# A change to a kernel

A Trainium2 kernel in raw Bass. Each change is traced through the code before it is run; then its result is given, and at the end why.

## The inputs

From the reference program:

~~~python
kernel_name = 'mk_decoder_postln_d1_seqx_r4_445c36'
~~~

The reference program's inputs, by name, type and shape:

~~~text
x: float32 [4, 512, 512]
ctx_1024: float32 [4, 512, 256]
L0_attn_log_decay: float32 [16]
L0_attn_Wq: float32 [512, 512]
L0_attn_Wk: float32 [512, 512]
L0_attn_Wv: float32 [512, 512]
L0_attn_Wo: float32 [512, 512]
L0_attn_Wg1: float32 [512, 32]
L0_attn_Wg2: float32 [32, 512]
L0_attn_norm_w: float32 [512]
L0_xattn_Wq: float32 [128, 256]
L0_xattn_bq: float32 [128]
L0_xattn_Wk: float32 [128, 256]
L0_xattn_bk: float32 [128]
L0_ffn_gate_w: float32 [512, 1536]
L0_ffn_up_w: float32 [512, 1536]
L0_ffn_down_w: float32 [1536, 512]
L0_ffn_gate_scale: float32 [1536]
L0_ffn_up_scale: float32 [1536]
L0_ffn_down_scale: float32 [512]
~~~

## The kernel

This version passes the check below. Parts that the changes do not touch are left out, as marked.

~~~python
from contextlib import ExitStack
import concourse.bass as bass
from concourse import mybir
F32 = mybir.dt.float32
F32R = mybir.dt.float32r
F16 = mybir.dt.float16
BF16 = mybir.dt.bfloat16
U32 = mybir.dt.uint32
I32 = mybir.dt.int32
ALU = mybir.AluOpType
ACT = mybir.ActivationFunctionType
AX_X = mybir.AxisListType.X
P = 128
B, N, D = 4, 512, 512
H, HD = 16, 32
C = N // P
K = D // P
G = K
J = P // HD
CTX = 256
KC = CTX // P
FF = 1536
FT = FF // P
EPS = 1e-5
X2_SCALE = 1024.0
# ... lines 26 to 32 stand in the diff
def f32v(ap):
    return ap.bitcast(F32)
def build(nc, x, ctx_in, ld, wq, wk, wv, wo, wg1, wg2, nw, xwq, xbq, xwk, xbk,
          gate_w, up_w, down_w, gate_s, up_s, down_s, out):
    x_t = x.rearrange("b (t p) d -> (b t) p d", p=P)
    out_t = out.rearrange("b (t p) d -> (b t) p d", p=P)
    x1_dram = nc.dram_tensor("x1_scratch", (B * C, P, D), F32, kind="Internal").ap()
# ... lines 40 to 43 left out
    with ExitStack() as top:
        def sem(name):
            return top.enter_context(nc.semaphore(name))
        def sb(name, shape, dt=F32, stack=top):
            return stack.enter_context(nc.sbuf_tensor(name, shape, dt))
        bank = [top.enter_context(nc.psum_tensor(f"bank{i}", [P, 512], F32)) for i in range(8)]
        ident = sb("ident", [P, P])
        wgu = sb("wgu", [P, 2, K, FF], F16)
        wdn = sb("wdn", [P, FT, D], BF16)
        neg_half = sb("neg_half", [P, H])
        eps_tile = sb("eps_tile", [P, 1])
        ones = sb("ones", [P, 1], BF16)
        one = sb("one", [P, 1])
        half = sb("half", [P, FT])
        with ExitStack() as ph:
# ... lines 59 to 65 stand in the diff
            xt_lo = s1("xt_lo", [P, K, N], F32R)
            qt_hi = s1("qt_hi", [P, N], F32R)
# ... lines 68 to 71 left out
            probs = s1("probs", [P, C, J, P])
# ... lines 73 to 75 left out
            kn = s1("kn", [P, C - 1, P])
# ... lines 77 to 81 left out
            state = s1("state", [P, C - 1, HD])
            decay = s1("decay", [P, G, J, P])
            qdec = s1("qdec", [P, G, P])
            kdec_t = s1("kdec_t", [P, H])
            head_rows = s1("head_rows", [P, J])
# ... lines 87 to 108 stand in the diff
            wq_raw = wdn[:, 4:12, :].rearrange("p f d -> p (f d)").bitcast(F32).rearrange("p (k d) -> p k d", k=K)
# ... lines 110 to 117 stand in the diff
            ramp = qd[:, 0, 1, :]
            wq_loaded, wk_loaded, wv_loaded, wo_loaded = (
                sem("wq_loaded"), sem("wk_loaded"), sem("wv_loaded"), sem("wo_loaded"))
            small_loaded = sem("small_loaded")
            g1raw_loaded, g2raw_loaded, ld_loaded = sem("g1raw_loaded"), sem("g2raw_loaded"), sem("ld_loaded")
            const_done, iota_done, tables_done, masks_exp = (
                sem("const_done"), sem("iota_done"), sem("tables_done"), sem("masks_exp"))
            masks_done, ramps_done, wo_scaled = sem("masks_done"), sem("ramps_done"), sem("wo_scaled")
# ... lines 126 to 135 stand in the diff
            pa_ps, xt_done, xth_done, qkv_done = sem("pa_ps"), sem("xt_done"), sem("xth_done"), sem("qkv_done")
            b5_ps, b5_done, g1h_done = sem("b5_ps"), sem("b5_done"), sem("g1h_done")
# ... lines 138 to 144 stand in the diff
                sem("mv_ready"), sem("var_ready"), sem("rstd_ready"), sem("x1_ready"))
            V0 = C + 2
            def pa_use(name, i):
                if name == "v":
                    return V0 + i
                return (C if i == 0 else V0 + C + 2 * (i - 1)) + (name == "k")
            def pa_result(b, n):
                return PA_USES * (b + 1) + n + 1
            def xt_read(b, t):
                return C * b + t + 1
# ... lines 155 to 164 stand in the diff
                return B5_USES * b + n + 1
            def b5_free(b, n):
                return B5_USES * b + n + 1
            def b5_read(b, n):
# ... lines 169 to 222 stand in the diff
                for st in first_batch_start():
                    stage(*st)
                with eng.Fori(0, B - 1) as i:
                    for st in heads(i, i + 1) + outputs_and_values(i, i + 1):
                        stage(*st)
                for st in last_batch():
                    if st[0] == "X":
                        x_stage(0, st[1:])
# ... lines 231 to 245 stand in the diff
        with ExitStack() as ph:
            def s2(name, shape, dt=F32):
# ... lines 248 to 328 left out
            def pipeline(eng, x_stage, inner_tile, down_tile):
                with eng.Fori(0, B - 1) as i:
                    schedule(x_stage, inner_tile, down_tile, i, i + 1)
# ... lines 332 to 349 stand in the diff
                def loop():
                    sp.wait_ge(x1_ready, B * C)
# ... lines 352 to 358 stand in the diff
                        for t in range(C):
                            sp.wait_ge(xp_done, xp_read(i, XM + t))
                            sp.dma_start(x1n[:, t, :], x1_dram[(i + 1) * C + t]).then_inc(x1_loaded[t], 16)
                        for t in range(C):
                            store(i, t)
                    for t in range(C):
# ... lines 365 to 371 stand in the diff
                    nc.gpsimd.tensor_tensor(ve[:, t:t + 1], mv[:, t, 1:2], eps_tile[:], ALU.add
                                            ).then_inc(ve_sem, 1)
                    pool.wait_ge(ve_sem, n)
                    nc.gpsimd.tensor_tensor(rstd[:, t:t + 1], ve[:, t:t + 1], neg_half[:, 0:1], ALU.pow
                                            ).then_inc(rstd_sem, 1)
                def x_stage(b, st):
                    if st[0] == "weights":
                        pool.sem_inc(flo_done, 2)
# ... lines 380 to 407 left out
            def scalar_phase2(act):
                def high(b, n, dst, src, **kw):
                    act.wait_ge(xp_ps, xp_result(b, n))
                    nc.scalar.activation(dst, src, **kw).then_inc(xhi_done, 1)
                def blocks(b, n):
                    return xp(b, n)[:].rearrange("p (k c) -> p k c", k=K)
                def x_stage(b, st):
                    if st[0] == "weights":
                        act.wait_ge(xw_ps, 1)
                        for i in range(2):
                            nc.scalar.activation(xw_hi[:, i, :, :],
                                                 bank[0][:, i * CTX:(i + 1) * CTX].rearrange("p (k c) -> p k c", k=KC),
# ... lines 420 to 425 stand in the diff
                    elif st[0] == "scales":
# ... lines 427 to 568 left out
            def vector_phase2(dve):
# ... lines 570 to 614 left out
                def x_stage(b, st):
                    if st[0] == "weights":
# ... lines 617 to 622 left out
                        for i in range(2):
                            src = bank[0][:, i * CTX:(i + 1) * CTX].rearrange("p (k c) -> p k c", k=KC)
# ... lines 625 to 628 left out
                        dve.drain().then_inc(xw_done, 2)
                        dve.wait_ge(sc_loaded, 32)
                        nc.vector.tensor_scalar(tanh_scale[:], gs[:], 0.5 / X2_SCALE, None, ALU.mult
# ... lines 632 to 634 left out
                    elif st[0] == "scales":
# ... lines 636 to 641 stand in the diff
                    elif st[0] == "ctx":
                        for k in range(KC):
                            low(b, CT + k, ct_lo[:, k, :], f32v(ct_hi[:, k, :]), xp(b, CT + k)[:])
                    elif st[0] == "qk":
# ... lines 646 to 723 left out
        with nc.Block() as block:
            @block.sync
# ... lines 726 to 736 stand in the diff
                for r in range(4):
                    sp.dma_start(g1raw[:, :, r * HD:(r + 1) * HD], wg1.rearrange("(k p) c -> p k c", p=P)
                                  ).then_inc(g1raw_loaded, 16)
                    sp.dma_start(g2raw[r * HD:(r + 1) * HD, :], wg2).then_inc(g2raw_loaded, 16)
                sp.dma_start(wo_raw, wo.rearrange("(k p) n -> p k n", p=P)).then_inc(wo_loaded, 16)
                def load_raw(b, r):
                    n = b * PREP + r
                    if r < 6:
                        src = (gate_t, up_t)[r // 3][b, :, (r % 3) * 512:(r % 3 + 1) * 512]
                    else:
# ... lines 747 to 788 stand in the diff
            @block.gpsimd
            def _(pool):
                def set_up(part):
                    if part == 0:
                        nc.gpsimd.memset(ident[:], 0.0).then_inc(ident_zero, 1)
# ... lines 794 to 807 left out
                            nc.gpsimd.tensor_tensor(w_lo["wv"][:, k, :], wv_raw[:, k, :], f32v(w_hi["wv"][:, k, :]),
                                                    ALU.subtract).then_inc(wlo_done, 1)
# ... lines 810 to 827 left out
                            nc.gpsimd.tensor_tensor(w_lo["wo"][:, k, :], wo_raw[:, k, :], f32v(w_hi["wo"][:, k, :]),
                                                    ALU.subtract).then_inc(wlo_done, 1)
                def stage(name, b, *a):
# ... lines 831 to 844 left out
                    elif name == "q_decay":
# ... lines 846 to 849 left out
                        if isinstance(b, int) and g == 0:
                            pool.wait_ge(tables_done, 1)
                        pool.wait_ge(qkv_done, qkv_read(b, pa_use("q", g)))
                        nc.gpsimd.tensor_tensor(
                            qd[:, g % 2, :, :], qf[:, P:N].rearrange("p (c s) -> p c s", c=C - 1),
# ... lines 855 to 869 stand in the diff
            def _(act):
# ... lines 871 to 890 left out
                def stage(name, b, *a):
# ... lines 892 to 941 left out
                    elif name == "k_turned":
# ... lines 943 to 946 left out
                        for j in range(J):
                            h = a[0] * J + j
                            r = slice(j * HD, (j + 1) * HD)
                            mm = nc.scalar.activation(kn[:, :, r], turned[:, :, r], ACT.Identity,
                                                      scale=kdec_t[:, h:h + 1])
                        mm.then_inc(b5_done, 1)
                    elif name == "gate":
                        act.wait_ge(b5_ps, b5_result(b, b5_use("gate", a[0])))
# ... lines 955 to 961 stand in the diff
                        act.wait_ge(bc_ps, n)
                        nc.scalar.activation(rs_wide[:].rearrange("p c (j e) -> p (c j) e", j=J),
                                             rs[:, g, :].unsqueeze(2).to_broadcast([P, C * J, HD]), ACT.Copy
                                             ).then_inc(rs_wide_done, 1)
# ... lines 966 to 972 stand in the diff
                run(act, stage, *scalar_phase2(act))
            @block.tensor
            def _(pe):
                pe.sem_inc(pa_ps, PA_USES)
                pe.sem_inc(wo_ps, 1)
# ... lines 978 to 984 stand in the diff
                        pe.wait_ge(b5_done, b5_read(b, b5_use("state", g)))
                    span = slice(c * P, (c + 1) * P)
                    for j in range(J):
                        cols = slice((g * J + j) * HD, (g * J + j + 1) * HD)
                        mm = nc.tensor.matmul(bank[4][j * HD:(j + 1) * HD, span], v[:, c, cols], probs[:, c, j, :],
                                              start=(c == 0), stop=(c == 0), skip_group_check=True)
                    if c >= 1:
                        for j in range(J):
                            r = slice(j * HD, (j + 1) * HD)
                            mm = nc.tensor.matmul(bank[4][r, span], state[r, c - 1, :], qd[r, g % 2, c - 1, :],
                                                  start=False, stop=True, skip_group_check=True)
                    mm.then_inc(pv_done, 1)
                def stage(name, b, *a):
                    first_batch = isinstance(b, int) and b == 0
                    if name == "x":
# ... lines 1000 to 1019 stand in the diff
                        n = pa_use(name, g)
                        if name == "q" and g == 0:
                            pe.wait_ge(xt_done, xt_read(b, C - 1))
                        if first_batch and g == 0:
# ... lines 1024 to 1026 left out
                        for k in range(K):
                            for i, (wt, xt) in enumerate(((w_hi, xt_hi), (w_hi, xt_lo), (w_lo, xt_hi))):
                                mm = nc.tensor.matmul(bank[n % 2][:], wt["w" + name][:, k, g * P:(g + 1) * P],
# ... lines 1030 to 1039 left out
                                mm = nc.tensor.matmul(bank[n % 2][:], xt[:, k, t * P:(t + 1) * P], wt["wv"][:, k, :],
                                                      start=(k + i == 0), stop=(k == K - 1 and i == 2))
# ... lines 1042 to 1069 left out
                    elif name == "k_turned":
                        g = a[0]
                        pe.wait_ge(qkv_done, qkv_read(b, pa_use("k", g)))
                        pe.wait_ge(b5_done, b5_free(b, b5_use("kn", g)))
                        for c in range(C - 1):
                            mm = nc.tensor.transpose(bank[5][:, c * P:(c + 1) * P], kf[:, c * P:(c + 1) * P], ident[:])
                        mm.then_inc(b5_ps, 1)
                    elif name == "state":
# ... lines 1078 to 1084 stand in the diff
                                mm = nc.tensor.matmul(bank[5][j * HD:(j + 1) * HD, c * HD:(c + 1) * HD],
                                                      kn[:, c, j * HD:(j + 1) * HD], v[:, c, cols],
                                                      start=True, stop=True)
                        mm.then_inc(b5_ps, 1)
                    elif name == "gate":
                        g = a[0]
                        pe.wait_ge(b5_done, b5_free(b, b5_use("gate", g)))
                        nc.tensor.matmul(bank[5][:], wg2_st[:, g * P:(g + 1) * P], g1_st[:], start=True, stop=True
                                         ).then_inc(b5_ps, 1)
                    elif name == "tables":
                        pe.wait_ge(head_rows_step, 1 + J)
# ... lines 1096 to 1121 stand in the diff
                            for i, (ot, wt) in enumerate(((ot_hi, w_hi), (ot_hi, w_lo), (ot_lo, w_hi))):
                                mm = nc.tensor.matmul(bank[6 + c % 2][:], ot[:, c % 2, k, :], wt["wo"][:, k, :],
                                                      start=(k + i == 0), stop=(k == K - 1 and i == 2))
                        mm.then_inc(wo_ps, 1)
                run(pe, stage, *tensor_phase2(pe))
            @block.vector
            def _(dve):
# ... lines 1129 to 1135 left out
                def set_up(part):
                    if part == 0:
                        dve.sem_inc(b5_done, 1)
# ... lines 1139 to 1146 stand in the diff
                            nc.vector.memset(head_rows[j * HD:(j + 1) * HD, j:j + 1], 1.0).then_inc(head_rows_step, 1)
                        dve.wait_ge(iota_done, 3)
# ... lines 1149 to 1156 left out
                    elif part == 2:
# ... lines 1158 to 1161 left out
                        nc.vector.tensor_copy(wg1_b[:, :, q], g1raw[:, :, q]).then_inc(wg_hi_done, 1)
                        dve.wait_ge(g2raw_loaded, 64)
                        nc.vector.tensor_copy(wg2_st[:], g2raw).then_inc(wg_hi_done, 1)
                        dve.wait_ge(small_loaded, 16)
                        dve.wait_ge(wo_loaded, 16)
                        for k in range(K):
                            nc.vector.tensor_scalar(wo_raw[:, k, :], wo_raw[:, k, :], nw_p[:, k:k + 1],
# ... lines 1169 to 1175 stand in the diff
                        set_up(a[0])
                        return
                    if name == "prep":
                        r = a[0]
                        n = b * PREP + r + 1
                        dve.wait_ge(prep_done, n if r == 0 else n - 1)
                        dve.wait_ge(raw_loaded[r % 2], 16 * (b * (PREP // 2 + (r + 1) % 2) + r // 2 + 1))
# ... lines 1183 to 1216 left out
                    elif name == "state":
# ... lines 1218 to 1221 left out
                        for c in range(1, C - 1):
                            dve.wait_ge(state_step, 2 * m + c)
                            nc.vector.scalar_tensor_tensor(
                                out=state[:, c, :], in0=state[:, c - 1, :], scalar=qdec[:, g, P - 1:P],
                                in1=bank[5][:, c * HD:(c + 1) * HD], op0=ALU.mult, op1=ALU.add
                                ).then_inc((state_step, b5_done)[c // (C - 2)], 1)
                    elif name == "gated":
                        g = a[0]
                        if g == 0:
                            dve.wait_ge(wlo_done, 2 * K + 2)
                        dve.wait_ge(b5_done, b5_read(b, b5_use("gate", g)))
                        dve.wait_ge(pv_done, C * (b * G + g + 1))
                        nc.vector.scalar_tensor_tensor(out=og[:, g, :], in0=gt[:].rearrange("p c s -> p (c s)"),
                                                       scalar=1.0, in1=bank[4][:], op0=ALU.add, op1=ALU.mult
# ... lines 1236 to 1249 stand in the diff
                        dve.wait_ge(oth_done, b * C + c + 1)
                        nc.vector.tensor_tensor(ot_lo[:, c % 2, :, :], og[:, :, c * P:(c + 1) * P],
                                                f32v(ot_hi[:, c % 2, :, :]), ALU.subtract).then_inc(ot_done, 1)
# ... lines 1253 to 1268 stand in the diff
_INS = ['x', 'ctx_1024', 'L0_attn_log_decay', 'L0_attn_Wq', 'L0_attn_Wk', 'L0_attn_Wv', 'L0_attn_Wo',
        'L0_attn_Wg1', 'L0_attn_Wg2', 'L0_attn_norm_w', 'L0_xattn_Wq', 'L0_xattn_bq', 'L0_xattn_Wk',
        'L0_xattn_bk', 'L0_ffn_gate_w', 'L0_ffn_up_w', 'L0_ffn_down_w', 'L0_ffn_gate_scale',
        'L0_ffn_up_scale', 'L0_ffn_down_scale']
def kernel(**inputs):
# ... lines 1274 to 1279 left out
    for name in _INS:
        a = _np.ascontiguousarray(inputs[name])
        arrays[f"in_{name}_dram"] = a
        args.append(nc.dram_tensor(f"in_{name}_dram", a.shape, _mybir.dt.from_np(a.dtype), kind="ExternalInput").ap())
    args.append(nc.dram_tensor("out_0_dram", (B, N, D), _mybir.dt.float32, kind="ExternalOutput").ap())
# ... lines 1285 to 1287 left out
~~~

## The check

Each version is built for the chip and then run in the instruction-level simulator with its race detector on. The run must end, and the outputs must be finite and agree with the reference within bounds. A version can fail by a data race, a semaphore race, a deadlock, NaN or inf, wrong values, a read of memory that it has not written, or a refusal by the build. The simulator fills memory that was never written with NaN and refuses most reads of bytes that still belong to an earlier tile.

## Change 1, to the kernel above

~~~diff
--- before.py
+++ after.py
@@ -26,7 +26,7 @@
 FUSE_TOP = 2.0 ** 15
 GROUP_SCALE = HD * 4.0
 PA_USES = C + C + 2 * G
-B5_USES = 1 + 4 * G
+B5_USES = 1 + 3 * G
 XP_USES = 24
 PREP = 9
 QKV_USES = C + 2 * G
@@ -59,7 +59,7 @@
             def s1(name, shape, dt=F32):
                 return sb(name, shape, dt, ph)
             w_hi, w_lo = {}, {}
-            for w in ("wq", "wk", "wv"):
+            for w in ("wv", "wq", "wk"):
                 w_hi[w] = s1(f"{w}_hi", [P, K, D], F32R)
                 w_lo[w] = s1(f"{w}_lo", [P, K, D], F32R)
             xt_hi = s1("xt_hi", [P, K, N], F32R)
@@ -87,22 +87,21 @@
             ramp_p = s1("ramp_p", [P, 1])
             ramp_pi = s1("ramp_pi", [P, 1], I32)
             raw = s1("raw", [P, 2, 512])
-            xin = s1("xin", [P, 2, D])
+            magic = s1("magic", [P, 2, 512])
             rs_wide = s1("rs_wide", [P, C, P])
             w_hi["wo"] = s1("wo_hi", [P, K, D], F32R)
             w_lo["wo"] = s1("wo_lo", [P, K, D], F32R)
             og = s1("og", [P, G, N])
             ot_hi = s1("ot_hi", [P, 2, K, P], F32R)
             ot_lo = s1("ot_lo", [P, 2, K, P], F32R)
-            y = s1("y", [P, 2, D])
+            xy = s1("xy", [P, C, D])
             osq = s1("osq", [P, C, P])
-            magic = s1("magic", [P, 2, 512])
             ss_e = s1("ss_e", [P, G, C * J])
             rs = s1("rs", [P, G, C * J])
             bst = s1("bst", [P, 6])
-            mv = s1("mv", [P, 2])
-            var_e = s1("var_e", [P, 1])
-            rstd = s1("rstd", [P, 1])
+            mv = s1("mv", [P, C, 2])
+            var_e = s1("var_e", [P, C])
+            rstd = s1("rstd", [P, C])
             ldb = s1("ldb", [P, H])
             ldp = s1("ldp", [P, G])
             nw_p = s1("nw_p", [P, K])
@@ -110,8 +109,8 @@
             wk_raw = v[:]
             wv_raw = probs[:].rearrange("p c j n -> p c (j n)")
             wo_raw = og[:]
-            g1raw = y[:, 0, :].rearrange("p (k m) -> p k m", k=K)
-            g2raw = y[:, 1, :]
+            g1raw = raw[:, 0, :].rearrange("p (k m) -> p k m", k=K)
+            g2raw = raw[:, 1, :]
             diff_i = osq[:, 0, :].bitcast(I32)
             diff = osq[:, 1, :]
             ramp_i = qd[:, 0, 0, :].bitcast(I32)
@@ -126,10 +125,9 @@
             wqk_hi_done, wqk_lo_done, wvo_hi_done, wg_hi_done, wlo_done = (
                 sem("wqk_hi_done"), sem("wqk_lo_done"), sem("wvo_hi_done"), sem("wg_hi_done"), sem("wlo_done"))
             ident_zero, head_rows_step, wg1_zero = sem("ident_zero"), sem("head_rows_step"), sem("wg1_zero")
-            xin_loaded = [sem(f"xin{i}_loaded") for i in range(2)]
-            x23_loaded = [sem(f"x{2 + i}_loaded") for i in range(2)]
-            y_loaded = [sem(f"y{i}_loaded") for i in range(2)]
-            x1_stored = [sem(f"x1_{i}_stored") for i in range(2)]
+            x_loaded = [sem(f"x{t}_loaded") for t in range(C)]
+            y_loaded = [sem(f"y{t}_loaded") for t in range(C)]
+            x1_stored = [sem(f"x1_{t}_stored") for t in range(C)]
             raw_loaded = [sem(f"raw{i}_loaded") for i in range(2)]
             magic_exp, magic_ready, raw_added, prep_done = (
                 sem("magic_exp"), sem("magic_ready"), sem("raw_added"), sem("prep_done"))
@@ -138,7 +136,7 @@
             qhi_done, q_split, khi_done, k_split = sem("qhi_done"), sem("q_split"), sem("khi_done"), sem("k_split")
             qd_ready = sem("qd_ready")
             sc_ps, probs_done, pv_done, og_done = sem("sc_ps"), sem("probs_done"), sem("pv_done"), sem("og_done")
-            state_step, sq_ready = sem("state_step"), sem("sq_ready")
+            state_step, sq_ready, ss_ps, ss_done = sem("state_step"), sem("sq_ready"), sem("ss_ps"), sem("ss_done")
             rs_ready, rs_wide_done, bc_ps, bc_done = sem("rs_ready"), sem("rs_wide_done"), sem("bc_ps"), sem("bc_done")
             oth_done, ot_done, wo_ps, y_done = sem("oth_done"), sem("ot_done"), sem("wo_ps"), sem("y_done")
             mv_ready, var_ready, rstd_ready, x1_ready = (
@@ -155,10 +153,9 @@
             def qkv_read(b, n):
                 return QKV_USES * b + n - C + 1
             SC_BANK = (2, 3, 6, 7)
-            B5_ORDER = [("g1", 0), ("kn", 0), ("state", 0), ("gate", 0)]
+            B5_ORDER = [("kn", 0), ("g1", 0), ("state", 0), ("gate", 0)]
             for g in range(1, G):
-                B5_ORDER += [("kn", g), ("state", g), ("ss", g - 1), ("gate", g)]
-            B5_ORDER.append(("ss", G - 1))
+                B5_ORDER += [("kn", g), ("state", g), ("gate", g)]
             def b5_use(name, g):
                 return B5_ORDER.index((name, g))
             def b5_result(b, n):
@@ -169,54 +166,62 @@
                 return 1 + B5_USES * b + n + 1
             def heads(b, nb):
                 st = []
-                for g in range(G - 1):
-                    st += [("q", b, g + 1), ("scores", b, g), ("q_decay", b, g + 1), ("probs", b, g), ("state", b, g),
-                           ("q_split", b, g + 1)]
-                    if g >= 1:
-                        st.append(("prep", b, 2 * g))
-                    st.append(("k", b, g + 1))
+                for g in range(G):
+                    later = (b, g + 1) if g < G - 1 else (nb, 0)
+                    scores = [("scores", b, g)]
+                    if g >= 2:
+                        scores.append(("heads_back", b, g - 2))
+                    scores.append(("probs", b, g))
+                    if g == G - 1 and nb is None:
+                        return st
+                    q = [("q",) + later]
+                    st += q + scores if g == 0 else scores + q
+                    st.append(("q_decay",) + later)
                     if g >= 1:
                         st.append(("ss", b, g - 1))
-                    st += [("values", b, g, 0), ("values", b, g, 1), ("k_split", b, g + 1), ("gate", b, g),
-                           ("values", b, g, 2), ("values", b, g, 3), ("gated", b, g), ("k_turned", b, g + 1)]
-                    if g == G - 2 and nb is not None:
-                        st += [("x", nb, 0), ("x", nb, 1)]
-                    st.append(("prep", b, 2 * g + 1))
-                g = G - 1
-                if nb is not None:
-                    st += [("scores", b, g), ("probs", b, g), ("x", nb, 2), ("state", b, g), ("x", nb, 3),
-                           ("ss", b, g - 1), ("gate", b, g), ("values", b, g, 0), ("values", b, g, 1),
-                           ("values", b, g, 2), ("values", b, g, 3), ("prep", b, 2 * g), ("gated", b, g),
-                           ("heads_back", b, 0), ("heads_back", b, 1), ("q", nb, 0), ("q_decay", nb, 0),
-                           ("q_split", nb, 0), ("ss", b, g), ("k", nb, 0), ("heads_back", b, 2), ("k_split", nb, 0),
-                           ("prep", b, 2 * g + 1)]
+                    st += [("q_split",) + later, ("state", b, g)]
+                    if g in (1, 3):
+                        st.append(("prep", b, (2, 5)[g // 2]))
+                    st.append(("k",) + later)
+                    for c in range(C):
+                        if g == G - 2 and nb is not None:
+                            st.append(("x", nb, c))
+                        st.append(("values", b, g, c))
+                        if c == 0:
+                            st.append(("k_split",) + later)
+                        if c == 1:
+                            st.append(("gate", b, g))
+                    st.append(("gated", b, g))
+                    if g >= 1:
+                        st.append(("wide", b, g - 1))
+                    st += [("k_turned",) + later, ("prep", b, (1, 3, 4, 6)[g])]
                 return st
             def outputs_and_values(b, nb):
                 g = G - 1
-                return [("g1", nb), ("v", nb, 0), ("heads_back", b, g), ("ot", b, 0), ("ot", b, 1), ("v", nb, 1),
-                        ("out", b, 0), ("v", nb, 2), ("prep", b, PREP - 1), ("ot", b, 2), ("out", b, 1), ("v", nb, 3),
-                        ("ot", b, 3), ("out", b, 2), ("k_turned", nb, 0), ("prep", nb, 0), ("out", b, 3), ("end", b)]
+                return [("g1", nb), ("ss", b, g), ("v", nb, 0), ("heads_back", b, g - 1), ("prep", b, 7),
+                        ("v", nb, 1), ("wide", b, g), ("heads_back", b, g), ("ot", b, 0), ("ot", b, 1),
+                        ("v", nb, 2), ("out", b, 0), ("prep", b, 8), ("ot", b, 2), ("v", nb, 3), ("out", b, 1),
+                        ("ot", b, 3), ("out", b, 2), ("prep", nb, 0), ("out", b, 3), ("end", b)]
             def first_batch_start():
                 return [("setup", 0, 0), ("x", 0, 0), ("x", 0, 1), ("x", 0, 2), ("x", 0, 3), ("setup", 0, 1),
                         ("masks", 0, 0), ("masks", 0, 1), ("masks", 0, 2), ("masks", 0, 3),
                         ("q", 0, 0), ("q_decay", 0, 0), ("q_split", 0, 0), ("k", 0, 0),
                         ("k_split", 0, 0), ("setup", 0, 2), ("v", 0, 0), ("prep", 0, 0), ("v", 0, 1), ("v", 0, 2),
-                        ("v", 0, 3), ("wo", 0), ("g1", 0), ("k_turned", 0, 0), ("tables", 0)]
+                        ("v", 0, 3), ("wo", 0), ("k_turned", 0, 0), ("g1", 0), ("tables", 0)]
             def last_batch():
                 b, g = B - 1, G - 1
                 st = heads(b, None)
                 loads = st.index(("k", b, g)) + 1
-                return st[:loads] + [("X", "loads")] + st[loads:] + [
-                    ("scores", b, g), ("probs", b, g), ("prep", b, 2 * g), ("state", b, g), ("X", "weights"),
-                    ("ss", b, g - 1), ("gate", b, g), ("X", "ctx"), ("values", b, g, 0), ("values", b, g, 1),
-                    ("values", b, g, 2), ("values", b, g, 3), ("gated", b, g), ("X", "qk"), ("ss", b, g),
-                    ("prep", b, 2 * g + 1), ("X", "en", 0, 1), ("heads_back", b, 0), ("heads_back", b, 1),
-                    ("X", "x1t", 0, 1), ("X", "en", 2, 3), ("heads_back", b, 2), ("heads_back", b, 3),
-                    ("prep", b, 2 * g + 2), ("X", "x1t", 2, 3),
+                return [("X", "first loads")] + st[:loads] + [("X", "loads")] + st[loads:] + [
+                    ("X", "weights"), ("prep", b, 5), ("ss", b, g - 1), ("state", b, g), ("X", "ctx"), ("gate", b, g),
+                    ("values", b, g, 0), ("values", b, g, 1), ("values", b, g, 2), ("values", b, g, 3),
+                    ("X", "qk"), ("gated", b, g), ("wide", b, g - 1), ("prep", b, 6), ("X", "en", 0, 1), ("ss", b, g),
+                    ("prep", b, 7), ("X", "x1t", 0, 1), ("heads_back", b, g - 1), ("X", "en", 2, 3), ("wide", b, g),
+                    ("prep", b, 8), ("X", "x1t", 2, 3), ("heads_back", b, g),
                     ("X", "at", 0, 1), ("ot", b, 0), ("ot", b, 1), ("X", "at", 2, 3), ("out", b, 0),
-                    ("X", "squares", 0),
-                    ("X", "xm", 0), ("out", b, 1), ("ot", b, 2), ("X", "squares", 1),
-                    ("X", "xm", 1), ("out", b, 2), ("ot", b, 3), ("X", "squares", 2),
+                    ("X", "squares", 0), ("ot", b, 2),
+                    ("X", "xm", 0), ("out", b, 1), ("ot", b, 3), ("X", "squares", 1),
+                    ("X", "xm", 1), ("out", b, 2), ("X", "squares", 2),
                     ("X", "squares", 3), ("X", "xm", 2), ("out", b, 3), ("end", b),
                     ("X", "xm", 3), ("X", "x2t", 0, 1), ("X", "norms"), ("X", "x2t", 2, 3), ("X", "scales")]
             def run(eng, stage, x_stage, inner_tile, down_tile):
@@ -231,15 +236,17 @@
                     else:
                         stage(*st)
                 pipeline(eng, x_stage, inner_tile, down_tile)
-            def run_loads(sp, stage, first_loads, loop):
+            def run_loads(sp, stage, first_loads, later_loads, loop):
                 for st in first_batch_start():
                     stage(*st)
                 with sp.Fori(0, B - 1) as i:
                     for st in heads(i, i + 1) + outputs_and_values(i, i + 1):
                         stage(*st)
                 for st in last_batch():
-                    if st == ("X", "loads"):
+                    if st == ("X", "first loads"):
                         first_loads()
+                    elif st == ("X", "loads"):
+                        later_loads()
                     elif st[0] != "X":
                         stage(*st)
                 loop()
@@ -332,18 +339,19 @@
                 schedule(x_stage, inner_tile, down_tile, B - 1, None)
             def sync_phase2(sp):
                 def first_loads():
-                    sp.wait_ge(pa_ps, PA_USES * (B + 1))
+                    sp.wait_ge(pa_ps, pa_result(B - 1, pa_use("v", C - 1)))
                     sp.dma_start(xw_raw[:, 0, :], xwq).then_inc(xw_loaded, 16)
                     sp.dma_start(xw_raw[:, 1, :], xwk).then_inc(xw_loaded, 16)
                     sp.dma_start(cn[:], ctx_t[0]).then_inc(cn_loaded, 16)
-                    for s in x1_stored:
-                        sp.wait_ge(s, 16 + 32)
-                    for t in range(C):
-                        sp.dma_start(x1n[:, t, :], x1_dram[t]).then_inc(x1_loaded[t], 16)
                     sp.dma_start(xb[:, 0:1], xbq.rearrange("(p a) -> p a", a=1)).then_inc(xb_loaded, 16)
                     sp.dma_start(xb[:, 1:2], xbk.rearrange("(p a) -> p a", a=1)).then_inc(xb_loaded, 16)
                     sp.dma_start(gs[:], gate_s.rearrange("(f p) -> p f", p=P), allow_slow_non_contiguous=True).then_inc(sc_loaded, 16)
                     sp.dma_start(us[:], up_s.rearrange("(f p) -> p f", p=P), allow_slow_non_contiguous=True).then_inc(sc_loaded, 16)
+                def later_loads():
+                    sp.wait_ge(pa_ps, PA_USES * (B + 1))
+                    for t in range(C):
+                        sp.wait_ge(x1_stored[t], 16 + 16)
+                        sp.dma_start(x1n[:, t, :], x1_dram[t]).then_inc(x1_loaded[t], 16)
                 def store(i, t):
                     sp.wait_ge(out_ready, i * C + t + 1)
                     sp.dma_start(out_t[i * C + t], y3[:, t, :]).then_inc(out_stored[t], 16)
@@ -352,7 +360,7 @@
                     sp.dma_start(down_b[:], down_s.rearrange("(a n) -> a n", a=1).to_broadcast([P, D])
                                  ).then_inc(down_loaded, 16)
                     for s in x1_stored:
-                        sp.wait_ge(s, 16 + 16 * B * C // 2)
+                        sp.wait_ge(s, 16 + 16 * B)
                     with sp.Fori(0, B - 1) as i:
                         sp.wait_ge(xp_ps, xp_result(i, CT + KC - 1))
                         sp.dma_start(cn[:], ctx_t[i + 1]).then_inc(cn_loaded, 16)
@@ -365,7 +373,7 @@
                         store(B - 1, t)
                     for t in range(C):
                         sp.wait_ge(out_stored[t], 16 * (B + 1))
-                return first_loads, loop
+                return first_loads, later_loads, loop
             def gpsimd_phase2(pool):
                 def rstd_op(mv, ve, rstd, t, mv_sem, ve_sem, rstd_sem, n):
                     pool.wait_ge(mv_sem, n)
@@ -420,6 +428,7 @@
                                                  ACT.Copy, scale=(-1.0, 1.0)[i]).then_inc(xwh_done, 1)
                     elif st[0] == "squares":
                         act.wait_ge(og_done, 1 + B * G)
+                        act.wait_ge(prep_done, 1 + B * PREP)
                         for n in range(SQ_ACT + 10 * st[1] // 4, SQ_ACT + 10 * (st[1] + 1) // 4):
                             dst, w = sq_piece(n)
                             nc.scalar.activation(dst, w, ACT.Square).then_inc(sq_act, 1)
@@ -636,6 +645,7 @@
                         finish_scales()
                     elif st[0] == "squares":
                         dve.wait_ge(og_done, 1 + B * G)
+                        dve.wait_ge(prep_done, 1 + B * PREP)
                         for n in range(SQ_DVE + 10 * st[1] // 4, SQ_DVE + 10 * (st[1] + 1) // 4):
                             dst, w = sq_piece(n)
                             nc.vector.tensor_tensor(dst, w, w, ALU.mult).then_inc(sq_dve, 1)
@@ -726,11 +736,12 @@
             def _(sp):
                 sp.dma_start(wq_raw, wq.rearrange("(k p) n -> p k n", p=P)).then_inc(wq_loaded, 16)
                 def load_x(b, t):
-                    sp.dma_start(xin[:, t % 2, :], x_t[b * C + t]).then_inc(xin_loaded[t % 2], 16)
-                for t in range(2):
-                    load_x(0, t)
-                for t in range(2):
-                    sp.dma_start(raw[:, t, :], x_t[2 + t]).then_inc(x23_loaded[t], 16)
+                    sp.wait_ge(x1_stored[t], 16 * b)
+                    sp.dma_start(xy[:, t, :], x_t[b * C + t]).then_inc(x_loaded[t], 16)
+                def load_y(b, t):
+                    sp.dma_start(xy[:, t, :], x_t[b * C + t]).then_inc(y_loaded[t], 16)
+                for t in range(C):
+                    sp.dma_start(xy[:, t, :], x_t[t]).then_inc(x_loaded[t], 16)
                 sp.dma_start(wk_raw, wk.rearrange("(k p) n -> p k n", p=P)).then_inc(wk_loaded, 16)
                 sp.dma_start(nw_p[:], nw.rearrange("(k p) -> p k", p=P), allow_slow_non_contiguous=True
                               ).then_inc(small_loaded, 16)
@@ -747,42 +758,35 @@
                         src = down_t[b * 3 + (r - 6)]
                     sp.wait_ge(prep_done, n + 1 if r == 0 else n)
                     sp.dma_start(raw[:, r % 2, :], src).then_inc(raw_loaded[r % 2], 16)
-                def load_y(b, c):
-                    sp.wait_ge(x1_stored[c % 2], 32 * b + 16 * (c // 2) + 16)
-                    sp.dma_start(y[:, c % 2, :], x_t[b * C + c]).then_inc(y_loaded[c % 2], 16)
                 def store_x1(b, c):
                     sp.wait_ge(x1_ready, b * C + c + 1)
-                    sp.dma_start(x1_dram[b * C + c], y[:, c % 2, :]).then_inc(x1_stored[c % 2], 16)
+                    sp.dma_start(x1_dram[b * C + c], xy[:, c, :]).then_inc(x1_stored[c], 16)
                 def stage(name, b, *a):
                     if name == "x":
                         t = a[0]
-                        if isinstance(b, int):
-                            if t == 3:
-                                sp.wait_ge(pa_ps, pa_result(b, 3))
-                                load_raw(b, 0)
-                                load_raw(b, 1)
-                        elif t < 2:
-                            sp.wait_ge(pa_ps, pa_result(b, t))
-                            load_x(b, t + 2)
+                        sp.wait_ge(pa_ps, pa_result(b, t))
+                        if not isinstance(b, int):
+                            load_y(b - 1, t)
+                    elif name == "setup" and a[0] == 2:
+                        sp.wait_ge(wlo_done, K + 2)
+                        load_raw(b, 0)
+                        load_raw(b, 1)
                     elif name == "prep":
                         if a[0] + 2 < PREP:
                             load_raw(b, a[0] + 2)
                         elif a[0] == PREP - 1 and not isinstance(b, int):
                             load_raw(b + 1, 0)
                             load_raw(b + 1, 1)
-                    elif name == "scores" and a[0] == 0:
+                    elif name == "scores" and a[0] == 1:
                         if not isinstance(b, int):
-                            for t in range(2):
-                                sp.wait_ge(pa_ps, pa_result(b, t + 2))
+                            for t in range(C):
                                 load_x(b + 1, t)
-                    elif name == "scores" and a[0] == G - 1:
-                        sp.wait_ge(wlo_done, K + 2)
-                        load_y(b, 0)
-                        load_y(b, 1)
+                        else:
+                            for t in range(C):
+                                sp.wait_ge(x1_stored[t], 16 * B)
+                                load_y(b, t)
                     elif name == "out" and a[0] >= 1:
                         store_x1(b, a[0] - 1)
-                        if a[0] + 1 < C:
-                            load_y(b, a[0] + 1)
                     elif name == "end":
                         store_x1(b, C - 1)
                 run_loads(sp, stage, *sync_phase2(sp))
@@ -855,15 +859,16 @@
                             qdec[:, g, :].unsqueeze(1).to_broadcast([P, C - 1, P]), ALU.mult).then_inc(qd_ready, 1)
                     elif name == "ss":
                         g = a[0]
-                        pool.wait_ge(b5_done, b5_read(b, b5_use("ss", g)))
+                        pool.wait_ge(ss_done, b * G + g + 1)
                         nc.gpsimd.tensor_tensor(rs[:, g, :], ss_e[:, g, :], neg_half[:], ALU.pow).then_inc(rs_ready, 1)
                     elif name == "out":
-                        n = b * C + a[0] + 1
+                        c = a[0]
+                        n = b * C + c + 1
                         pool.wait_ge(mv_ready, n)
-                        nc.gpsimd.tensor_tensor(var_e[:], mv[:, 1:2], eps_tile[:], ALU.add
+                        nc.gpsimd.tensor_tensor(var_e[:, c:c + 1], mv[:, c, 1:2], eps_tile[:], ALU.add
                                                 ).then_inc(var_ready, 1)
                         pool.wait_ge(var_ready, n)
-                        nc.gpsimd.tensor_tensor(rstd[:], var_e[:], neg_half[:, 0:1], ALU.pow
+                        nc.gpsimd.tensor_tensor(rstd[:, c:c + 1], var_e[:, c:c + 1], neg_half[:, 0:1], ALU.pow
                                                 ).then_inc(rstd_ready, 1)
                 run(pool, stage, *gpsimd_phase2(pool))
             @block.scalar
@@ -955,7 +960,7 @@
                         act.wait_ge(og_done, b * G + a[0] + 1)
                         nc.scalar.activation(gt[:], bank[5][:].rearrange("p (c d) -> p c d", c=C), ACT.Tanh, scale=0.5
                                              ).then_inc(b5_done, 1)
-                    elif name == "heads_back":
+                    elif name == "wide":
                         g = a[0]
                         n = b * G + g + 1
                         act.wait_ge(rs_ready, n)
@@ -966,7 +971,7 @@
                     elif name == "ot":
                         c = a[0]
                         if c == 0:
-                            act.wait_ge(bc_done, G * (b + 1))
+                            act.wait_ge(bc_done, 1 + G * (b + 1))
                         act.wait_ge(wo_ps, 1 + b * C + max(c - 1, 0))
                         nc.scalar.activation(ot_hi[:, c % 2, :, :], og[:, :, c * P:(c + 1) * P], ACT.Copy
                                              ).then_inc(oth_done, 1)
@@ -978,7 +983,10 @@
                 pe.sem_inc(bc_ps, 1)
                 def values(b, g, c):
                     if c == 0:
-                        pe.wait_ge(og_done, b * G + g + 1)
+                        if g == 0:
+                            pe.wait_ge(bc_done, 1 + b * G)
+                        else:
+                            pe.wait_ge(ss_done, b * G + g)
                         pe.wait_ge(probs_done, 1 + J * (b * G + g + 1))
                     if c == 1:
                         pe.wait_ge(qd_ready, b * G + g + 1)
@@ -1000,20 +1008,14 @@
                         t = a[0]
                         if first_batch and t == 0:
                             pe.wait_ge(const_done, 1)
-                        src = xin
-                        if first_batch and t >= 2:
-                            src = raw
-                            pe.wait_ge(x23_loaded[t % 2], 16)
-                            pe.sem_inc(xin_loaded[t % 2], 16)
-                        else:
-                            pe.wait_ge(xin_loaded[t % 2], 32 * b + 16 * (t // 2 + 1))
+                        pe.wait_ge(x_loaded[t], 16 * (b + 1))
                         if t >= 2:
                             pe.wait_ge(xt_done, xt_read(b, t - 2))
                         elif not first_batch:
                             pe.wait_ge(qkv_done, QKV_USES * b + t - 1)
                         for k in range(K):
                             mm = nc.tensor.transpose(bank[t % 2][:, k * P:(k + 1) * P],
-                                                     src[:, t % 2, k * P:(k + 1) * P], ident[:])
+                                                     xy[:, t, k * P:(k + 1) * P], ident[:])
                         mm.then_inc(pa_ps, 1)
                     elif name in ("q", "k"):
                         g = a[0]
@@ -1078,7 +1080,7 @@
                         g = a[0]
                         if g == 0:
                             pe.wait_ge(qkv_done, qkv_read(b, V0 + C - 1))
-                        pe.wait_ge(b5_done, b5_read(b, b5_use("kn", g)))
+                        pe.wait_ge(b5_done, b5_free(b, b5_use("state", g)))
                         for c in range(C - 1):
                             for j in range(J):
                                 cols = slice((g * J + j) * HD, (g * J + j + 1) * HD)
@@ -1096,26 +1098,31 @@
                     elif name == "ss":
                         g = a[0]
                         pe.wait_ge(sq_ready, b * G + g + 1)
-                        pe.wait_ge(b5_done, b5_free(b, b5_use("ss", g)))
+                        if g in (1, 2):
+                            pe.wait_ge(bc_done, 1 + b * G + g)
                         for c in range(C):
-                            mm = nc.tensor.matmul(bank[5][:, c * J:(c + 1) * J], osq[:, c, :], head_rows[:],
+                            mm = nc.tensor.matmul(bank[4][:, c * J:(c + 1) * J], osq[:, c, :], head_rows[:],
                                                   start=True, stop=True)
-                        mm.then_inc(b5_ps, 1)
+                        mm.then_inc(ss_ps, 1)
                     elif name == "heads_back":
                         g = a[0]
-                        n = b * G + g + 1
-                        pe.wait_ge(rs_wide_done, n)
-                        pe.wait_ge(probs_done, 1 + J * G * (b + 1))
-                        if g >= 2:
-                            pe.wait_ge(bc_done, n - 2)
+                        pe.wait_ge(rs_wide_done, b * G + g + 1)
+                        if g < 2:
+                            pe.wait_ge(og_done, 1 + b * G + g + 2)
+                        elif g == 2:
+                            pe.wait_ge(ss_done, G * (b + 1))
+                        else:
+                            pe.wait_ge(bc_done, 1 + b * G + g)
                         for c in range(C):
-                            mm = nc.tensor.transpose(bank[2 + g % 2][:, c * P:(c + 1) * P], rs_wide[:, c, :], ident[:])
+                            mm = nc.tensor.transpose(bank[4][:, c * P:(c + 1) * P], rs_wide[:, c, :], ident[:])
                         mm.then_inc(bc_ps, 1)
                     elif name == "out":
                         c = a[0]
                         if first_batch or not isinstance(b, int):
                             pe.wait_ge(wlo_done, 2 * K + 2)
                         pe.wait_ge(ot_done, b * C + c + 1)
+                        if c == 0:
+                            pe.wait_ge(probs_done, 1 + J * G * (b + 1))
                         if c >= 2:
                             pe.wait_ge(y_done, 1 + b * C + c - 1)
                         for k in range(K):
@@ -1139,8 +1146,9 @@
                         dve.sem_inc(probs_done, 1)
                         dve.sem_inc(y_done, 1)
                         dve.sem_inc(og_done, 1)
-                        dve.sem_inc(x1_stored[0], 16)
-                        dve.sem_inc(x1_stored[1], 16)
+                        dve.sem_inc(bc_done, 1)
+                        for t in range(C):
+                            dve.sem_inc(x1_stored[t], 16)
                         nc.vector.memset(head_rows[:], 0.0).then_inc(head_rows_step, 1)
                         dve.wait_ge(head_rows_step, 1)
                         for j in range(J):
@@ -1169,7 +1177,7 @@
                                                     GROUP_SCALE ** 0.5 / 2, ALU.mult, ALU.mult).then_inc(wo_scaled, 1)
                 def x1(b, c):
                     dve.wait_ge(rstd_ready, b * C + c + 1)
-                    nc.vector.tensor_scalar(y[:, c % 2, :], y[:, c % 2, :], mv[:, 0:1], rstd[:],
+                    nc.vector.tensor_scalar(xy[:, c, :], xy[:, c, :], mv[:, c, 0:1], rstd[:, c:c + 1],
                                             ALU.subtract, ALU.mult).then_inc(x1_ready, 1)
                 def stage(name, b, *a):
                     if name == "setup":
@@ -1236,14 +1244,13 @@
                                                        ).then_inc(og_done, 1)
                     elif name == "ss":
                         g = a[0]
-                        n = b5_use("ss", g)
-                        dve.wait_ge(b5_ps, b5_result(b, n))
-                        nc.vector.tensor_scalar(ss_e[:, g, :], bank[5][:, 0:C * J], EPS * GROUP_SCALE, None, ALU.add
-                                                ).then_inc(b5_done, 1)
+                        dve.wait_ge(ss_ps, b * G + g + 1)
+                        nc.vector.tensor_scalar(ss_e[:, g, :], bank[4][:, 0:C * J], EPS * GROUP_SCALE, None, ALU.add
+                                                ).then_inc(ss_done, 1)
                     elif name == "heads_back":
                         g = a[0]
                         dve.wait_ge(bc_ps, 1 + b * G + g + 1)
-                        nc.vector.tensor_tensor(og[:, g, :], og[:, g, :], bank[2 + g % 2][:], ALU.mult
+                        nc.vector.tensor_tensor(og[:, g, :], og[:, g, :], bank[4][:], ALU.mult
                                                 ).then_inc(bc_done, 1)
                     elif name == "ot":
                         c = a[0]
@@ -1253,16 +1260,16 @@
                     elif name == "out":
                         c = a[0]
                         n = b * C + c + 1
+                        dve.wait_ge(wo_ps, 1 + n)
+                        dve.wait_ge(y_loaded[c], 16 * (b + 1))
+                        nc.vector.tensor_tensor(xy[:, c, :], bank[6 + c % 2][:], xy[:, c, :], ALU.add
+                                                ).then_inc(y_done, 1)
+                        dve.wait_ge(y_done, 1 + n)
+                        nc.vector.bn_stats(bst[:], xy[:, c, :])
+                        dve.drain()
+                        nc.vector.bn_aggr(mv[:, c, :], bst[:]).then_inc(mv_ready, 1)
                         if c >= 1:
                             x1(b, c - 1)
-                        dve.wait_ge(wo_ps, 1 + n)
-                        dve.wait_ge(y_loaded[c % 2], 32 * b + 16 * (c // 2 + 1))
-                        nc.vector.tensor_tensor(y[:, c % 2, :], bank[6 + c % 2][:], y[:, c % 2, :], ALU.add
-                                                ).then_inc(y_done, 1)
-                        dve.wait_ge(y_done, 1 + n)
-                        nc.vector.bn_stats(bst[:], y[:, c % 2, :])
-                        dve.drain()
-                        nc.vector.bn_aggr(mv[:], bst[:]).then_inc(mv_ready, 1)
                     elif name == "end":
                         x1(b, C - 1)
                 run(dve, stage, *vector_phase2(dve))
~~~

### Trace

**Step 1, inventory.**
- B5_USES goes from 17 to 13, and B5_ORDER drops `ss` and starts with kn0, g1.
- Weight tiles are allocated wv, wq, wk. `magic` moves next to `raw`. `xin` and `y` become `xy [P,C,D]`. mv, var_e and rstd get a column per tile.
- g1raw and g2raw alias `raw` instead of `y`.
- x_loaded, y_loaded and x1_stored become four semaphores each. ss_ps and ss_done are new.
- heads, outputs_and_values, first_batch_start and last_batch are reordered. `wide` is split from `heads_back`.
- Phase 2 loads are split into first and later. The `squares` stages of ScalarE and VectorE gain a prep_done wait.
- SP load and store stages are rewritten.
- `ss` and `heads_back` move from banks 5 and 2/3 to bank 4. bc_done gains an initial 1.
- `out` on PE takes the probs_done wait. DVE `out` runs x1(c-1) after bn_aggr(c).

**Step 2, bank 5 count.** The first four uses plus 3 × 3 make 13 = 1 + 3·4. Stage order per batch is k_turned 0, g1, state 0, gate 0, k_turned 1, state 1, gate 1, and so on. In the loop, k_turned(nb,0) ends `heads` and g1(nb) opens `outputs_and_values`, which matches the order; the first batch lists k_turned, then g1. State 0 has index 2, and `b5_free(b, b5_use("state", g))` waits for 13b+3, the initial 1 plus the kn0 and g1 reads. For later g it equals the kn read. DVE state increments b5_done once, at c=2. The order agrees.

**Step 3, bank 4 through one batch.** Does each new writer wait for the previous reader?
- values 0 waits bc_done ≥ 1+4b: the initial 1 and all earlier multiplications.
- ss 0 waits sq_ready ≥ 4b+1. The squares come from og, which gated 0 writes after reading bank 4. The squaring lines are left out, but that input exists only after gated.
- values 1 waits ss_done ≥ 4b+1.
- heads_back 0 waits og_done ≥ 1+4b+2, which is gated 1.
- ss 1 waits bc_done ≥ 1+4b+1; values 2 waits ss_done ≥ 4b+2.
- heads_back 1 waits og_done ≥ 1+4b+3; ss 2 waits bc_done ≥ 1+4b+2; values 3 waits ss_done ≥ 4b+3.
- ss 3 follows gated 3 by sq_ready. heads_back 2 waits ss_done ≥ 4b+4. heads_back 3 waits bc_done ≥ 1+4b+3.

The last batch keeps the same relative order, with X stages between. Every handover has its wait.

**Step 4, has_written bits.** The Trainium skill's page on PSUM says that a first matmul clears the bits of the whole bank in its quadrants. values at c=0 has `start=(c == 0)` in each of the four quadrants after ss and transposes used the bank. Columns for c=1..3 then overwrite and the state product adds. No ss or transpose into bank 4 is issued between c=0 and c=3 of one g. The sums survive the sharing.

**Step 5, rs_wide and osq.** `wide` waits bc_ps ≥ n, with bc_ps starting at 1, so transpose n-1 has read rs_wide. Wide 1 stands after heads_back 0, wide 2 after heads_back 1, wide 3 after heads_back 2: no cycle. osq for g can be rewritten only after gated g, which needs pv_done of g. PE issued ss(g-1) before those values, and matmuls complete in order.

**Step 6, xy.** x_loaded[t] reaches 16 for batch 0. At i=0, scores 1 runs load_x(1,t), waiting x1_stored ≥ 16, the initial increment. SP has already waited on pa_ps in stage x, so batch 0's transposes are finished. PE x(1,t) waits x_loaded ≥ 32. load_y(0,t) follows pa_result(1,t). DVE out waits y_loaded[c] ≥ 16; the store takes x1_stored to 32. At i=1, load_x(2,t) waits 32. At i=2, load_x(3,t) waits 48. The last batch runs load_y(3,t) at x1_stored ≥ 64 = 16 + 3 stores, and y_loaded reaches 64. The loop drain of 16+16·4 = 80 is right.

**Step 7, DVE out.** bn_stats(c) rewrites bst after bn_aggr(c-1). Has that read ended? `dve.wait_ge(y_done, 1 + n)` waits for an instruction queued behind bn_aggr(c-1) on a strict FIFO. x1(c-1) reads its own mv and rstd columns behind rstd_ready ≥ bC+c. Pool rewrites rstd[c] in the next batch only after a later mv_ready, behind x1.

**Step 8, raw.** g1raw is loaded into `raw`, which x no longer occupies. load_raw(0,0) waits wlo_done ≥ K+2, the wait that formerly protected y. The exact pool order is in lines left out. All DMAs it needs were issued earlier, so SP cannot hang there. Preps run 0 | 1 | 2,3 | 4 | 5,6 | 7,8, each once; the last batch has 1 to 8. prep(b,2) allows load 4 at prep_done ≥ 9b+4, the initial 1 plus three. The total is 1+36, so the squares wait is met, since prep 8 precedes squares 0 on DVE.

**Step 9, banks 6 and 7; ot.** PE out at c=0 now waits probs_done ≥ 1+16(b+1), covering the score banks. ot waits bc_done ≥ 1+4(b+1), adjusted to the initial 1. Any bc_done wait in the left-out scores lines would be weaker by one, but banks 2 and 3 no longer hold heads_back data.

**Step 10, q ordering.** x(nb) comes at g=2 after k(b,3), so the pa order x, q0, k0, v, q1 holds. x t=0 waits qkv_done ≥ 12nb-1, the q3 read. q_decay(nb,0) now precedes values(b,3); it uses slot 0, last read by g=2. Its guard is in left-out lines 846 to 849.

**Step 11, phase 2 overlap.** first_loads waits pa_result(3, 9), the last v product. It frees the wv tiles, now the first allocated, 16 KiB. Whether xw_raw, cn, xb, gs and us lie there depends on left-out lines 248 to 328. later_loads waits for all PA uses and each x1_stored ≥ 32, batch 0 stored. x1n is covered if it lies over the weights or xt. Some of the other X stages moved earlier, and their buffers and xp banks are unseen too. "first loads" on compute engines meets chains of named comparisons, as "loads" does.

**Step 12, space.** xin plus y equal xy, and the small tiles grow by 48 bytes. That is little growth.

**Step 13, weighing.** No printed line leads to a failure. The riskiest new access is ss and heads_back in bank 4, closed by the ss_done, og_done and bc_done waits of step 3. The remaining doubt is a race between early phase 2 writes or xp banks and phase 1 tiles, which printed lines cannot show. The forecast is a pass, with a data race as the likeliest alternative.

Verdict before the run: it passes the check (chance of passing: 70 in 100).

### Result

The version deadlocked.

~~~text
DeadlockException: Deadlock detected!
simulate(): machine quiescent with 62 timeline(s) still parked — deadlock:
  core 0 I-1350: parked on SemWait { wait: SyncWait { sync_type: semaphore, id: 199, ant_name: Some("xp_ps"), wait_mode: sem_ge_imm, wait_value: Some(1), wait_reg: None }, receive_overhead_ns: 8 }
  core 0 I-292: parked on SemWait { wait: SyncWait { sync_type: semaphore, id: 140, ant_name: Some("prep_done"), wait_mode: sem_ge_imm, wait_value: Some(35), wait_reg: None }, receive_overhead_ns: 0 }
  core 0 I-3013: parked on SemWait { wait: SyncWait { sync_type: semaphore, id: 164, ant_name: Some("bc_done"), wait_mode: sem_ge_imm, wait_value: Some(15), wait_reg: None }, receive_overhead_ns: 29 }
[cut]
~~~

## Trying a fix

The `bc_done` wait for 15 is PE's in `ss` for b = 3, g = 2: `1 + b * G + g`. It needs the initial 1 and 14 multiplications, so `heads_back` 1 of the last batch must have run. The new `heads` puts `scores` 3, `heads_back` 1 and `probs` 3 in the list `scores`, but with nb None it executes `return st` before adding that list. `last_batch` formerly named scores and probs itself and now names none of the three. All engines skip them, and bc_done stops at 14. The `prep_done` wait for 35 is SP's `load_raw(3, 8)`; the xp_ps wait for 1 likely follows too. A repair can return the list as well; there its order matches the loop's and it precedes `("X", "weights")`.

~~~diff
--- before.py
+++ after.py
@@ -174,5 +174,5 @@
                     scores.append(("probs", b, g))
                     if g == G - 1 and nb is None:
-                        return st
+                        return st + scores
                     q = [("q",) + later]
                     st += q + scores if g == 0 else scores + q
~~~

The last batch regains its fourth score group, and `heads_back` 1 takes bc_done to 15, so `ss` 2 can run. Its transpose waits for og_done 16, which gated 2 supplies, and wide 1 precedes it. The probs_done total becomes 1 + 64, as `out` needs. No space or semaphore total grows. The insertion index of k stays. A race between phase 2's earlier stages and phase 1 tiles may have been hidden; a pass remains more likely. Chance of passing: 77 in 100.

The patched version passed the check.

The pass confirms that the missing stages caused the deadlock, and the feared phase 2 race did not show; the patched version was not run on a chip. The patch cures the fault and gives up nothing of the change. The head of the tail in `last_batch()` could have named the stages instead. The forecast's "No space or semaphore total grows" is false: probs_done and bc_done both end higher than in the failing version.

## Why change 1 failed

A count that a wait asks for must be supplied by increments that do not stand behind that wait. Before the change `heads` looped over `range(G - 1)`, and the tail of `last_batch()` named the last group's scores and probs and all four `heads_back` stages. By the code the semaphore cannot reach its value, so a chip would hang too; the Trainium skill's page on debugging hangs names an unsatisfiable set of semaphore waits as a usual cause.

The trace in hindsight. Step 3 went wrong with "The last batch keeps the same relative order, with X stages between." The list was never expanded for `nb is None`. Doing so at g=3 shows `scores` being built and left out, and the tail beginning with `("X", "weights"), ("prep", b, 5), ("ss", b, g - 1)`. Step 3 had the deciding wait in hand, "ss 2 waits bc_done ≥ 1+4b+2", and did not set it against the supply.

Step 5 makes the same assumption: "wide 2 after heads_back 1" fails in batch 3, where heads_back 1 does not exist. Step 9 accepts `pe.wait_ge(probs_done, 1 + J * G * (b + 1))`, which is 65 for b=3, without counting `probs` stages; at J increments each, which the factor in the wait implies though the `probs` lines are left out, 15 stages give 61. Its `bc_done` wait of 17 for `ot` is out of reach too, since 15 `heads_back` stages give 16.

Step 8 counted the preps of the last batch stage by stage; the same count for scores, probs and heads_back would have exposed the gap. Its claim that the squares wait is met presumes that DVE gets that far. Step 13's "No printed line leads to a failure" is false as well: `return st` and the tail of `last_batch()` are both printed.

To carry over. When a change rewrites schedule lists with an early return for the last trip, expand that trip's list in full and count each stage name once per index, then set the increments those stages give against the waits that remain.
